# A change to a kernel

A Trainium2 kernel in raw Bass. Each change is traced through the code before it is run; then its result is given, and at the end why.

## The inputs

From the reference program:

~~~python
kernel_name = 'mk_conv_preact_d4_conv_nchw2048_r4_3a6150'
~~~

The reference program's inputs, by name, type and shape:

~~~text
x: float32 [4, 512, 16, 16]
L0_conv_w1: float32 [64, 512]
L0_conv_b1: float32 [64]
L0_conv_w2: float32 [64, 512]
L0_conv_b2: float32 [64]
L0_conv_w3: float32 [512, 512]
L0_conv_b3: float32 [512]
L0_conv_alpha: float32 [1]
L1_conv_conv_w: float32 [512, 512, 1, 9]
L1_conv_conv_b: float32 [512]
L1_conv_prelu_a: float32 []
L2_conv_w1: float32 [64, 512]
L2_conv_b1: float32 [64]
L2_conv_w2: float32 [64, 512]
L2_conv_b2: float32 [64]
L2_conv_w3: float32 [512, 512]
L2_conv_b3: float32 [512]
L2_conv_alpha: float32 [1]
L3_conv_W: float32 [512, 512, 9, 1]
L3_conv_b: float32 [512]
~~~

## The kernel

This version passes the check below.

~~~python
from contextlib import ExitStack
import concourse.bass as bass
from concourse import mybir
from concourse.alu_op_type import AluOpType as ALU
F32 = mybir.dt.float32
BF16 = mybir.dt.bfloat16
ACT = mybir.ActivationFunctionType
AX_X = mybir.AxisListType.X
P = 128
N = 4
C = 512
K = C // P
T = 16
POS = T * T
PC = POS // P
D = C // 8
G = 32
CG = C // G
COLS = N * T
NC = N * K
EPS = 1e-5
B12_0, B3_0, AL_0, CB_1, PA_1, B12_2, B3_2, AL_2, CB_3, NPAR = 0, 1, 5, 6, 10, 11, 12, 16, 17, 21
SETS = 2
PARTS = 3
PAIR = 2
PHASES = [(0, (0,), 0), (0, (0,), 1), (0, (1,), 0), (0, (2,), 0), (0, (1,), 1),
          (1, (0,), 0), (1, (1,), 0), (1, (2,), 0), (0, (2,), 1), (1, (0, 1, 2), 1)]
class NormSems:
    def __init__(self, sem, l):
        self.stats = sem(f"stats_ready{l}")
        self.mean = sem(f"mean_summed{l}")
        self.vadd = sem(f"set_variances_ready{l}")
        self.var = sem(f"var_summed{l}")
        self.gvar = sem(f"gvar_ready{l}")
        self.rstd = sem(f"rstd_ready{l}")
        self.done = sem(f"norm_ready{l}")
class AttentionSems:
    def __init__(self, sem, l):
        self.xn_ready = sem(f"xn_ready{l}")
        self.xnT_mm = sem(f"xnT_mm{l}")
        self.xnT_copied = sem(f"xnT_copied{l}")
        self.e_mm = sem(f"e_mm{l}")
        self.e_ready = sem(f"e_ready{l}")
        self.a_mm = sem(f"a_mm{l}")
        self.r_ready = sem(f"r_ready{l}")
        self.s_mm = sem(f"s_mm{l}")
        self.nmx_ready = sem(f"nmx_ready{l}")
        self.exp_done = sem(f"exp_done{l}")
        self.p_ready = sem(f"p_ready{l}")
        self.pt_mm = sem(f"pt_mm{l}")
        self.pt_copied = sem(f"pt_copied{l}")
        self.o_mm = sem(f"o_mm{l}")
        self.rx_done = sem(f"rx_done{l}")
        self.x_done = sem(f"x_done{l}")
        self.chain = sem(f"softmax_chain{l}")
class ScanSems:
    def __init__(self, sem, l):
        pairs = range(K // PAIR)
        self.w = sem(f"weight_parts_ready{l}")
        self.first = sem(f"first_state{l}")
        self.bias = sem(f"input_bias{l}")
        self.inb = [sem(f"inputs_ready{l}_{n}") for n in range(N)]
        self.y = [sem(f"products_done{l}_{u}") for u in pairs]
        self.terms = [sem(f"low_lin_ready{l}_{u}") for u in pairs]
        self.rest = [sem(f"state_rest_ready{l}_{u}") for u in pairs]
        self.state = [sem(f"state_ready{l}_{u}") for u in pairs]
        self.parts = [sem(f"state_parts_ready{l}_{u}") for u in pairs]
        self.taken = sem(f"state_taken{l}")
def preact_stack(nc, a):
    with ExitStack() as ctx:
        def sb(name, shape, dt=F32):
            return ctx.enter_context(nc.sbuf_tensor(name, shape, dt))
        def sem(name):
            return ctx.enter_context(nc.semaphore(name))
        bank = [ctx.enter_context(nc.psum_tensor(f"bank{b}", [P, 512], F32)) for b in range(8)]
        x0 = sb("x0", [P, N, K, POS])
        par = sb("par", [P, NPAR])
        ident = sb("ident", [P, P])
        gavg = sb("gavg", [P, P])
        w12 = {l: sb(f"w12_{l}", [P, K, 2 * D]) for l in (0, 2)}
        w3 = {l: sb(f"w3_{l}", [P, K, C]) for l in (0, 2)}
        wc = {l: sb(f"wc_{l}", [P, K, C]) for l in (1, 3)}
        w_parts = {l: sb(f"w_parts_{l}", [P, PARTS, K, C], BF16) for l in (1, 3)}
        xw = sb("xw", [P, T, K, COLS])
        xh = sb("xh", [P, T, K, COLS])
        st = sb("st", [P, NC, SETS, 3])
        svar = sb("svar", [P, NC, SETS])
        dev = sb("dev", [P, NC, SETS])
        dev2 = sb("dev2", [P, NC, SETS])
        vadd = sb("vadd", [P, NC, SETS])
        gmean = sb("gmean", [P, NC])
        gvar = sb("gvar", [P, NC])
        mhalf = sb("mhalf", [P, NC])
        rstd = sb("rstd", [P, NC])
        mr = sb("mr", [P, NC])
        xn = [sb(f"xn{s}", [P, K, POS]) for s in range(2)]
        xnT = sb("xnT", [P, PC, C])
        e1 = sb("e1", [D, POS])
        e2 = sb("e2", [D, POS])
        prob = sb("prob", [P, PC, POS])
        probT = sb("probT", [P, PC, POS])
        mx = sb("mx", [P, PC])
        nmx = sb("nmx", [P, PC])
        rsum = sb("rsum", [P, PC])
        rrec = sb("rrec", [P, PC])
        rel = sb("rel", [P, K, POS])
        rx = sb("rx", [P, K, POS])
        state = sb("state", [P, 2, K, COLS])
        inb = sb("inb", [P, T, K, COLS])
        low = sb("low", [P, K, COLS])
        lin = sb("lin", [P, K, COLS])
        rest = sb("rest", [P, K, COLS])
        s_parts = sb("s_parts", [P, 2, PARTS, K, COLS], BF16)
        negb = sb("negb", [P, K])
        bmr = sb("bmr", [P, NC])
        oma = sb("oma", [P, 1])
        s_x = [sem(f"x_loaded{n}") for n in range(N)]
        s_small = sem("small_loaded")
        s_w12 = {l: sem(f"w12_loaded{l}") for l in (0, 2)}
        s_w3 = {l: sem(f"w3_loaded{l}") for l in (0, 2)}
        s_wc = {l: sem(f"wc_loaded{l}") for l in (1, 3)}
        s_rest = {l: sem(f"weight_rest_ready{l}") for l in (1, 3)}
        s_mhalf = sem("mhalf_set")
        s_out = sem("out_stored")
        norm = [NormSems(sem, l) for l in range(4)]
        att = {l: AttentionSems(sem, l) for l in (0, 2)}
        scan = {l: ScanSems(sem, l) for l in (1, 3)}
        s_dve = sem("vector_chain")
        def image_in(l, n):
            if l == 0:
                return x0[:, n]
            return xw.rearrange("p w k (n h) -> p n k h w", n=N)[:, n]
        def image_out(l, n):
            dst = xw if l == 0 else xh
            return dst.rearrange("p t k (n j) -> p n k t j", n=N)[:, n]
        def norm_rounds(l):
            return [(0, K), (K, NC)] if l == 0 else [(0, NC)]
        def image_pairs(engine, l, image):
            if l == 0:
                for n in (0, 1):
                    image(n, n)
            with engine.Fori(1 if l == 0 else 0, N // 2) as pair:
                for h in range(2):
                    image(pair * 2 + h, h)
        block = ctx.enter_context(nc.Block())
        @block.sync
        def _(sp):
            sp.dma_start(x0[:, 0], a["x"][:, 0]).then_inc(s_x[0], 16)
            sp.dma_start(gavg[:], a["gavg"]).then_inc(s_small, 16)
            sp.dma_start(par[:], a["par"]).then_inc(s_small, 16)
            sp.dma_start(ident[:], a["ident"]).then_inc(s_small, 16)
            sp.dma_start(w3[0][:], a["w3_0"]).then_inc(s_w3[0], 16)
            for n in range(1, N):
                sp.dma_start(x0[:, n], a["x"][:, n]).then_inc(s_x[n], 16)
            sp.dma_start(wc[1][:], a["wc1"]).then_inc(s_wc[1], 16)
            sp.dma_start(w12[2][:], a["w12_2"]).then_inc(s_w12[2], 16)
            sp.dma_start(w3[2][:], a["w3_2"]).then_inc(s_w3[2], 16)
            sp.dma_start(wc[3][:], a["wc3"]).then_inc(s_wc[3], 16)
            with sp.Fori(0, T) as i:
                t = i * -1 + (T - 1)
                sp.wait_ge(scan[3].taken, i + T)
                sp.dma_start(a["out"][:, t], xh[:, t]).then_inc(s_out, 16)
            sp.wait_ge(s_out, 16 * T)
        @block.tensor
        def _(pe):
            def group_means(l, r):
                s = norm[l]
                c0, c1 = norm_rounds(l)[r]
                pe.wait_ge(s.stats, c1)
                if l == 0:
                    pe.wait_ge(s_small, 48)
                nc.tensor.matmul(bank[4][:, 0:(c1 - c0) * SETS], gavg[:], st[:, c0:c1, :, 1],
                                 start=True, stop=True).then_inc(s.mean, 1)
            def group_variances(l, r):
                s = norm[l]
                c0, c1 = norm_rounds(l)[r]
                pe.wait_ge(s.vadd, r + 1)
                nc.tensor.matmul(bank[5][:, 0:(c1 - c0) * SETS], gavg[:], vadd[:, c0:c1],
                                 start=True, stop=True).then_inc(s.var, 1)
            def attention(l):
                s = att[l]
                pe.wait_ge(s_w12[l], 16)
                def relu_branch(xn_s, m, done):
                    for k in range(K):
                        mm = nc.tensor.matmul(bank[2 + m // 2][:, m % 2 * POS:(m % 2 + 1) * POS],
                                              w3[l][:, k, m * P:(m + 1) * P], xn_s[:, k],
                                              start=(k == 0), stop=(k == K - 1))
                    if done:
                        mm.then_inc(s.a_mm, 1)
                def image(n, h):
                    other_norms = l == 0 and isinstance(n, int) and n == 0
                    for k in range(K):
                        pe.wait_ge(s.xn_ready, n * K + k + 1)
                        mm = nc.tensor.matmul(bank[1][:, 0:POS], w12[l][:, k], xn[h][:, k],
                                              start=(k == 0), stop=(k == K - 1))
                    mm.then_inc(s.e_mm, 1)
                    for pc in range(PC):
                        for k in range(K):
                            mm = nc.tensor.transpose(bank[6 + pc][:, k * P:(k + 1) * P],
                                                     xn[h][:, k, pc * P:(pc + 1) * P], ident[:])
                        mm.then_inc(s.xnT_mm, 1)
                    if isinstance(n, int) and n == 0 or l == 2:
                        pe.wait_ge(s_w3[l], 16)
                    relu_branch(xn[h], 0, False)
                    pe.wait_ge(s.e_ready, (n + 1) * 2)
                    for ic in range(PC):
                        mm = nc.tensor.matmul(bank[0][:, ic * POS:(ic + 1) * POS],
                                              e1[:, ic * P:(ic + 1) * P], e2[:], start=True, stop=True)
                    mm.then_inc(s.s_mm, 1)
                    if other_norms:
                        group_means(0, 1)
                    relu_branch(xn[h], 1, True)
                    if other_norms:
                        group_variances(0, 1)
                    relu_branch(xn[h], 2, False)
                    pe.wait_ge(s.p_ready, (n + 1) * PC)
                    for jc in range(PC):
                        for ic in range(PC):
                            mm = nc.tensor.transpose(bank[1 - jc][:, ic * P:(ic + 1) * P],
                                                     prob[:, ic, jc * P:(jc + 1) * P], ident[:])
                        mm.then_inc(s.pt_mm, 1)
                    relu_branch(xn[h], 3, True)
                    pe.wait_ge(s.xnT_copied, (n + 1) * PC)
                    pe.wait_ge(s.pt_copied, (n + 1) * PC)
                    for m in range(K):
                        for jc in range(PC):
                            mm = nc.tensor.matmul(bank[4 + m // 2][:, m % 2 * POS:(m % 2 + 1) * POS],
                                                  xnT[:, jc, m * P:(m + 1) * P], probT[:, jc],
                                                  start=(jc == 0), stop=(jc == PC - 1))
                        if m % 2:
                            mm.then_inc(s.o_mm, 1)
                        if m == 1:
                            pe.wait_ge(s.r_ready, (n + 1) * K)
                image_pairs(pe, l, image)
            def scan_layer(l):
                s = scan[l]
                pe.wait_ge(s.w, PARTS)
                def step(q, h):
                    seen = set()
                    for j, (u, parts, v) in enumerate(PHASES):
                        first = all(o[2] != v for o in PHASES[:j])
                        final = all(o[2] != v for o in PHASES[j + 1:])
                        todo = [(k, m, wp, part) for m in range(PAIR) for k in range(u * PAIR, (u + 1) * PAIR)
                                for wp in range(PARTS) for part in parts]
                        for n, (k, m, wp, part) in enumerate(todo):
                            if (u, part) not in seen:
                                pe.wait_ge(s.parts[u], q * PARTS + part + 1)
                                seen.add((u, part))
                            c = v * PAIR + m
                            mm = nc.tensor.matmul(
                                bank[(K // PAIR) * h + v][:, m * COLS:(m + 1) * COLS],
                                w_parts[l][:, wp, k, c * P:(c + 1) * P], s_parts[:, h, part, k],
                                start=first and n == 0, stop=final and n == len(todo) - 1, skip_group_check=True)
                        if final:
                            mm.then_inc(s.y[v], 1)
                with pe.Fori(0, T - 1) as i:
                    for h in range(2):
                        step(i * 2 + h, h)
            group_means(0, 0)
            group_variances(0, 0)
            attention(0)
            group_means(1, 0)
            group_variances(1, 0)
            scan_layer(1)
            group_means(2, 0)
            group_variances(2, 0)
            attention(2)
            group_means(3, 0)
            group_variances(3, 0)
            scan_layer(3)
        @block.scalar
        def _(act):
            act.dma_start(w12[0][:], a["w12_0"]).then_inc(s_w12[0], 16)
            def attention(l, b12, b3):
                s = att[l]
                def image(n, h):
                    act.wait_ge(s.e_mm, n + 1)
                    nc.scalar.activation(e1[:], bank[1][0:D, 0:POS], ACT.Relu,
                                         bias=par[0:D, b12:b12 + 1]).then_inc(s.e_ready, 1)
                    nc.scalar.activation(e2[:], bank[1][D:2 * D, 0:POS], ACT.Relu,
                                         bias=par[D:2 * D, b12:b12 + 1]).then_inc(s.e_ready, 1)
                    act.wait_ge(s.xnT_mm, n * PC + 1)
                    nc.scalar.copy(xnT[:, 0], bank[6][:]).then_inc(s.xnT_copied, 1)
                    act.wait_ge(s.nmx_ready, n + 1)
                    for ic in range(PC):
                        nc.scalar.activation(prob[:, ic], bank[0][:, ic * POS:(ic + 1) * POS], ACT.Exp,
                                             bias=nmx[:, ic:ic + 1], accum_out=rsum[:, ic:ic + 1])\
                            .then_inc(s.exp_done, 1)
                    for m in range(K):
                        if m == 0:
                            act.wait_ge(s.a_mm, n * 2 + 1)
                        if m == 2:
                            act.wait_ge(s.pt_mm, n * PC + 1)
                            nc.scalar.copy(probT[:, 0], bank[1][:, 0:POS]).then_inc(s.pt_copied, 1)
                            act.wait_ge(s.a_mm, n * 2 + 2)
                        nc.scalar.activation(rel[:, m], bank[2 + m // 2][:, m % 2 * POS:(m % 2 + 1) * POS],
                                             ACT.Relu, bias=par[:, b3 + m:b3 + m + 1]).then_inc(s.r_ready, 1)
                image_pairs(act, l, image)
            def scan_inputs(l, xr):
                act.wait_ge(scan[l].bias, 1)
                for n in (2, 3):
                    for k in range(K):
                        c = n * K + k
                        nc.scalar.activation(inb[:, 1:, k, n * T:(n + 1) * T], xr[:, 1:, k, n * T:(n + 1) * T],
                                             ACT.Identity, bias=bmr[:, c:c + 1], scale=rstd[:, c:c + 1])\
                            .then_inc(scan[l].inb[n], 1)
            act.wait_ge(s_small, 48)
            attention(0, B12_0, B3_0)
            scan_inputs(1, xw)
            attention(2, B12_2, B3_2)
            scan_inputs(3, xh)
        @block.vector
        def _(dve):
            chain = [0]
            def link(ins):
                chain[0] += 1
                ins.then_inc(s_dve, 1)
                dve.wait_ge(s_dve, chain[0])
            def image_stats(l, n, src):
                for k in range(K):
                    nc.vector.bn_stats(st[:, n * K + k].rearrange("p a b -> p (a b)"), src[:, k])\
                        .then_inc(norm[l].stats, 1)
            def set_variances(l, r):
                s = norm[l]
                c0, c1 = norm_rounds(l)[r]
                dve.wait_ge(s.stats, c1)
                nc.vector.tensor_scalar(svar[:, c0:c1], st[:, c0:c1, :, 2], SETS / POS, EPS, ALU.mult, ALU.add)\
                    .then_inc(s_dve, 1)
                chain[0] += 1
                dve.wait_ge(s.mean, r + 1)
                link(nc.vector.reduce_sum(gmean[:, c0:c1], bank[4][:, 0:(c1 - c0) * SETS]
                                          .rearrange("p (c s) -> p c s", s=SETS), AX_X))
                link(nc.vector.tensor_tensor(dev[:, c0:c1], st[:, c0:c1, :, 1],
                                             gmean[:, c0:c1].unsqueeze(2).to_broadcast([P, c1 - c0, SETS]),
                                             ALU.subtract))
                link(nc.vector.tensor_tensor(dev2[:, c0:c1], dev[:, c0:c1], dev[:, c0:c1], ALU.mult))
                nc.vector.tensor_tensor(vadd[:, c0:c1], svar[:, c0:c1], dev2[:, c0:c1], ALU.add)\
                    .then_inc(s.vadd, 1)
            def variances(l, r):
                s = norm[l]
                c0, c1 = norm_rounds(l)[r]
                dve.wait_ge(s.var, r + 1)
                nc.vector.reduce_sum(gvar[:, c0:c1], bank[5][:, 0:(c1 - c0) * SETS]
                                     .rearrange("p (c s) -> p c s", s=SETS), AX_X).then_inc(s.gvar, 1)
            def normalise_first(l):
                dve.wait_ge(norm[l].done, 1)
                for k in range(K):
                    dst = xn[0][:, k]
                    if l == 2:
                        dst = dst.rearrange("p (t j) -> p t j", t=T)
                    nc.vector.tensor_scalar(dst, image_in(l, 0)[:, k], rstd[:, k:k + 1], mr[:, k:k + 1],
                                            ALU.mult, ALU.subtract).then_inc(att[l].xn_ready, 1)
            def attention(l, alpha):
                s = att[l]
                def image(n, h):
                    other_norms = l == 0 and isinstance(n, int) and n == 0
                    dve.wait_ge(s.xnT_mm, n * PC + 2)
                    nc.vector.tensor_copy(xnT[:, 1], bank[7][:]).then_inc(s.xnT_copied, 1)
                    dve.wait_ge(s.s_mm, n + 1)
                    nc.vector.reduce_max(mx[:], bank[0][:].rearrange("p (c j) -> p c j", c=PC), AX_X)\
                        .then_inc(s.chain, 1)
                    dve.wait_ge(s.chain, n * 2 + 1)
                    nc.vector.tensor_scalar(nmx[:], mx[:], -1.0, None, ALU.mult).then_inc(s.nmx_ready, 1)
                    if other_norms:
                        set_variances(0, 1)
                    dve.wait_ge(s.exp_done, (n + 1) * PC)
                    nc.vector.reciprocal(rrec[:], rsum[:]).then_inc(s.chain, 1)
                    dve.wait_ge(s.chain, n * 2 + 2)
                    for ic in range(PC):
                        nc.vector.tensor_scalar(prob[:, ic], prob[:, ic], rrec[:, ic:ic + 1],
                                                par[:, alpha:alpha + 1], ALU.mult, ALU.mult)\
                            .then_inc(s.p_ready, 1)
                    if other_norms:
                        variances(0, 1)
                    def add_residual(m):
                        dve.wait_ge(s.r_ready, n * K + m + 1)
                        dst, r, x = rx[:, m], rel[:, m], image_in(l, n)[:, m]
                        if l == 2:
                            dst, r = (v.rearrange("p (t j) -> p t j", t=T) for v in (dst, r))
                        nc.vector.tensor_tensor(dst, r, x, ALU.add).then_inc(s.rx_done, 1)
                    add_residual(0)
                    add_residual(1)
                    dve.wait_ge(s.pt_mm, n * PC + 2)
                    nc.vector.tensor_copy(probT[:, 1], bank[0][:, 0:POS]).then_inc(s.pt_copied, 1)
                    add_residual(2)
                    add_residual(3)
                    for b in range(2):
                        dve.wait_ge(s.o_mm, n * 2 + b + 1)
                        for m in (2 * b, 2 * b + 1):
                            dve.wait_ge(s.rx_done, n * K + m + 1)
                            o, r = (v.rearrange("p (t j) -> p t j", t=T)
                                    for v in (bank[4 + b][:, m % 2 * POS:(m % 2 + 1) * POS], rx[:, m]))
                            nc.vector.tensor_tensor(image_out(l, n)[:, m], o, r, ALU.add).then_inc(s.x_done, 1)
                        for m in (2 * b, 2 * b + 1):
                            dve.wait_ge(s.x_done, n * K + m + 1)
                            nc.vector.bn_stats(st[:, n * K + m].rearrange("p a b -> p (a b)"),
                                               image_out(l, n)[:, m]).then_inc(norm[l + 1].stats, 1)
                image_pairs(dve, l, image)
            def scan_layer(l, xr, cb):
                s = scan[l]
                dve.wait_ge(norm[l].done, 1)
                def wide(v):
                    return v[:].rearrange("p (n k) -> p k n", n=N).unsqueeze(3).to_broadcast([P, K, N, T])
                x_0 = xr[:, 0].rearrange("p k (n j) -> p k n j", j=T)
                s_0 = state[:, 0].rearrange("p k (n j) -> p k n j", j=T)
                link(nc.vector.tensor_tensor(s_0, x_0, wide(rstd), ALU.mult))
                nc.vector.tensor_tensor(s_0, s_0, wide(mr), ALU.subtract).then_inc(s.first, 1)
                dve.wait_ge(s.first, 1)
                split = s_parts[:, 0]
                link(nc.vector.tensor_copy(split[:, 0], state[:, 0]))
                for u in range(K // PAIR):
                    dve.sem_inc(s.parts[u], 1)
                link(nc.vector.tensor_tensor(rest[:], state[:, 0], split[:, 0], ALU.subtract))
                link(nc.vector.tensor_copy(split[:, 1], rest[:]))
                for u in range(K // PAIR):
                    dve.sem_inc(s.parts[u], 1)
                link(nc.vector.tensor_tensor(split[:, 2], rest[:], split[:, 1], ALU.subtract))
                for u in range(K // PAIR):
                    dve.sem_inc(s.parts[u], 1)
                dve.wait_ge(s.bias, 1)
                for n in (0, 1):
                    for k in range(K):
                        c = n * K + k
                        nc.vector.tensor_scalar(inb[:, 1:, k, n * T:(n + 1) * T], xr[:, 1:, k, n * T:(n + 1) * T],
                                                rstd[:, c:c + 1], bmr[:, c:c + 1], ALU.mult, ALU.add)\
                            .then_inc(s.inb[n], 1)
                link(nc.vector.tensor_scalar(negb[:], par[:, cb:cb + K], -1.0, None, ALU.mult))
                def chunks(u):
                    return slice(u * PAIR, (u + 1) * PAIR)
                def product(u, h):
                    return bank[(K // PAIR) * h + u][:, 0:PAIR * COLS].rearrange("p (m c) -> p m c", m=PAIR)
                def relu_state(q, t, h, u):
                    dve.wait_ge(s.y[u], q + 1)
                    for k in range(u * PAIR, (u + 1) * PAIR):
                        last = nc.vector.scalar_tensor_tensor(
                            state[:, 1 - h, k], product(u, h)[:, k % PAIR], negb[:, k:k + 1], inb[:, t, k],
                            ALU.max, ALU.add)
                    last.then_inc(s.state[u], 1)
                    dve.wait_ge(s.state[u], q + 1)
                    nc.vector.tensor_copy(s_parts[:, 1 - h, 0, chunks(u)], state[:, 1 - h, chunks(u)])\
                        .then_inc(s.parts[u], 1)
                def prelu_low(q, t, h, u):
                    dve.wait_ge(s.y[u], q + 1)
                    nc.vector.tensor_tensor(low[:, chunks(u)], product(u, h),
                                            negb[:, chunks(u)].unsqueeze(2).to_broadcast([P, PAIR, COLS]),
                                            ALU.max).then_inc(s.terms[u], 1)
                def prelu_lin(q, t, h, u):
                    nc.vector.scalar_tensor_tensor(lin[:, chunks(u)], product(u, h), par[:, PA_1:PA_1 + 1],
                                                   inb[:, t, chunks(u)], ALU.mult, ALU.add)\
                        .then_inc(s.terms[u], 1)
                def prelu_first_part(q, t, h, u):
                    dve.wait_ge(s.terms[u], q * 2 + 2)
                    nc.vector.scalar_tensor_tensor(s_parts[:, 1 - h, 0, chunks(u)], low[:, chunks(u)], oma[:, 0:1],
                                                   lin[:, chunks(u)], ALU.mult, ALU.add).then_inc(s.parts[u], 1)
                def prelu_state(q, t, h, u):
                    nc.vector.scalar_tensor_tensor(state[:, 1 - h, chunks(u)], low[:, chunks(u)], oma[:, 0:1],
                                                   lin[:, chunks(u)], ALU.mult, ALU.add).then_inc(s.state[u], 1)
                def split_rest(q, t, h, u):
                    dve.wait_ge(s.parts[u], (q + 1) * PARTS + 1)
                    if l == 1:
                        dve.wait_ge(s.state[u], q + 1)
                    nc.vector.tensor_tensor(rest[:, chunks(u)], state[:, 1 - h, chunks(u)],
                                            s_parts[:, 1 - h, 0, chunks(u)], ALU.subtract).then_inc(s.rest[u], 1)
                def split_second(q, t, h, u):
                    dve.wait_ge(s.rest[u], q + 1)
                    nc.vector.tensor_copy(s_parts[:, 1 - h, 1, chunks(u)], rest[:, chunks(u)])\
                        .then_inc(s.parts[u], 1)
                def split_third(q, t, h, u):
                    dve.wait_ge(s.parts[u], (q + 1) * PARTS + 2)
                    nc.vector.tensor_tensor(s_parts[:, 1 - h, 2, chunks(u)], rest[:, chunks(u)],
                                            s_parts[:, 1 - h, 1, chunks(u)], ALU.subtract).then_inc(s.parts[u], 1)
                split = [(split_rest, 0), (split_second, 0), (split_third, 0),
                         (split_rest, 1), (split_second, 1), (split_third, 1)]
                stages = {
                    1: [(prelu_low, 0), (prelu_lin, 0), (prelu_first_part, 0), (prelu_state, 0),
                        (split_rest, 0), (prelu_low, 1), (split_second, 0), (prelu_lin, 1), (split_third, 0),
                        (prelu_first_part, 1), (prelu_state, 1)] + split[3:],
                    3: [(relu_state, 0)] + split[:3] + [(relu_state, 1)] + split[3:]}[l]
                def step(q, t, h):
                    if not (isinstance(q, int) and q == 0):
                        dve.wait_ge(s.taken, q)
                    for stage, u in stages:
                        stage(q, t, h, u)
                for n in range(N):
                    dve.wait_ge(s.inb[n], K)
                step(0, 1, 0)
                with dve.Fori(0, (T - 2) // 2) as i:
                    for h in range(2):
                        step(i * 2 + 1 + h, i * 2 + 2 + h, 1 - h)
                dve.wait_ge(s.taken, T - 1)
                step(T - 1, T - 2, 1)
                with dve.Fori(0, (T - 2) // 2) as i:
                    last = i * -2 + (T - 3)
                    for h in range(2):
                        step(i * 2 + T + h, last + -h, h)
            nc.vector.memset(mhalf[:], -0.5).then_inc(s_mhalf, 1)
            dve.wait_ge(s_x[0], 16)
            image_stats(0, 0, x0[:, 0])
            set_variances(0, 0)
            variances(0, 0)
            dve.wait_ge(s_x[1], 16)
            image_stats(0, 1, x0[:, 1])
            normalise_first(0)
            for n in range(2, N):
                dve.wait_ge(s_x[n], 16)
                image_stats(0, n, x0[:, n])
            dve.wait_ge(s_small, 48)
            nc.vector.tensor_scalar(oma[:], par[:, PA_1:PA_1 + 1], -1.0, 1.0, ALU.mult, ALU.add)\
                .then_inc(s_mhalf, 1)
            attention(0, AL_0)
            set_variances(1, 0)
            variances(1, 0)
            scan_layer(1, xw, CB_1)
            dve.wait_ge(scan[1].taken, 2 * T - 1)
            for n in range(N):
                image_stats(2, n, xw.rearrange("p w k (n h) -> p n k w h", n=N)[:, n])
            set_variances(2, 0)
            variances(2, 0)
            normalise_first(2)
            attention(2, AL_2)
            set_variances(3, 0)
            variances(3, 0)
            scan_layer(3, xh, CB_3)
        @block.gpsimd
        def _(pool):
            def inverse_std(l, r):
                s = norm[l]
                c0, c1 = norm_rounds(l)[r]
                pool.wait_ge(s.gvar, r + 1)
                nc.gpsimd.tensor_tensor(rstd[:, c0:c1], gvar[:, c0:c1], mhalf[:, c0:c1], ALU.pow).then_inc(s.rstd, 1)
                pool.wait_ge(s.rstd, r + 1)
                nc.gpsimd.tensor_tensor(mr[:, c0:c1], gmean[:, c0:c1], rstd[:, c0:c1], ALU.mult).then_inc(s.done, 1)
            def normalise_images(l):
                s = att[l]
                pool.wait_ge(norm[l].done, len(norm_rounds(l)))
                pool.wait_ge(s.xn_ready, K)
                def normalise(n, buf):
                    for k in range(K):
                        dst = xn[buf][:, k]
                        if l == 2:
                            dst = dst.rearrange("p (t j) -> p t j", t=T)
                        nc.gpsimd.tensor_scalar(dst, image_in(l, n)[:, k], rstd[:, n * K + k:n * K + k + 1],
                                                mr[:, n * K + k:n * K + k + 1], ALU.mult, ALU.subtract)\
                            .then_inc(s.xn_ready, 1)
                for n in range(1, N):
                    if n >= 2:
                        pool.wait_ge(s.a_mm, 2 * (n - 1))
                    normalise(n, n % 2)
            def split_weights(l):
                s = scan[l]
                pool.wait_ge(s_wc[l], 16)
                w = wc[l]
                nc.gpsimd.tensor_copy(w_parts[l][:, 0], w[:]).then_inc(s.w, 1)
                pool.wait_ge(s.w, 1)
                nc.gpsimd.tensor_tensor(w[:], w[:], w_parts[l][:, 0], ALU.subtract).then_inc(s_rest[l], 1)
                pool.wait_ge(s_rest[l], 1)
                nc.gpsimd.tensor_copy(w_parts[l][:, 1], w[:]).then_inc(s.w, 1)
                pool.wait_ge(s.w, 2)
                nc.gpsimd.tensor_tensor(w_parts[l][:, 2], w[:], w_parts[l][:, 1], ALU.subtract).then_inc(s.w, 1)
            def scan_layer(l, xr, cb):
                s = scan[l]
                pairs = range(K // PAIR)
                bias = par[:, cb:cb + K].unsqueeze(2).to_broadcast([P, K, COLS])
                pool.wait_ge(norm[l].done, 1)
                nc.gpsimd.tensor_tensor(bmr[:].rearrange("p (n k) -> p k n", n=N),
                                        par[:, cb:cb + K].unsqueeze(2).to_broadcast([P, K, N]),
                                        mr[:].rearrange("p (n k) -> p k n", n=N), ALU.subtract).then_inc(s.bias, 1)
                pool.wait_ge(s.first, 1)
                nc.gpsimd.tensor_tensor(inb[:, 0], state[:, 0], bias, ALU.add).then_inc(s.taken, 1)
                with pool.Fori(0, (T - 2) // 2) as i:
                    for h in range(2):
                        t = i * 2 + 1 + h
                        for u in pairs:
                            pool.wait_ge(s.state[u], t)
                        nc.gpsimd.tensor_tensor(inb[:, t], state[:, 1 - h], bias, ALU.add).then_inc(s.taken, 1)
                def add_state(j, t, h):
                    for u in pairs:
                        pool.wait_ge(s.state[u], j)
                    nc.gpsimd.tensor_tensor(xr[:, t], xr[:, t], state[:, h], ALU.add).then_inc(s.taken, 1)
                add_state(T - 1, T - 1, 1)
                with pool.Fori(0, (T - 2) // 2) as i:
                    last = i * -2 + (T - 2)
                    for h in range(2):
                        add_state(i * 2 + T + h, last + -h, h)
                add_state(2 * T - 2, 0, 0)
            pool.wait_ge(s_mhalf, 1)
            inverse_std(0, 0)
            inverse_std(0, 1)
            normalise_images(0)
            split_weights(1)
            inverse_std(1, 0)
            scan_layer(1, xw, CB_1)
            inverse_std(2, 0)
            normalise_images(2)
            split_weights(3)
            inverse_std(3, 0)
            scan_layer(3, xh, CB_3)
def kernel(**inputs):
    import numpy as np
    import concourse.bacc as bacc
    from concourse.bass_utils import run_bass_kernel_spmd
    def col(v):
        return np.asarray(v).reshape(K, P).T
    def weight(w):
        w = np.asarray(w)
        return np.ascontiguousarray(w.T.reshape(K, P, w.shape[0]).transpose(1, 0, 2))
    def whole(v):
        return np.repeat(np.asarray(v).reshape(1, 1), P, axis=0)
    i = {k: np.asarray(v) for k, v in inputs.items()}
    par = np.concatenate(
        [np.concatenate([i["L0_conv_b1"], i["L0_conv_b2"]])[:, None], col(i["L0_conv_b3"]), whole(i["L0_conv_alpha"]),
         col(i["L1_conv_conv_b"]), whole(i["L1_conv_prelu_a"]),
         np.concatenate([i["L2_conv_b1"], i["L2_conv_b2"]])[:, None], col(i["L2_conv_b3"]), whole(i["L2_conv_alpha"]),
         col(i["L3_conv_b"])], axis=1)
    group = np.arange(P) // CG
    arrays = {
        "x": np.ascontiguousarray(i["x"].reshape(N, K, P, T, T).transpose(2, 0, 1, 4, 3)).reshape(P, N, K, POS),
        "par": np.ascontiguousarray(par),
        "gavg": ((group[:, None] == group[None, :]) / (SETS * CG)).astype(np.float32),
        "ident": np.eye(P, dtype=np.float32),
        "w12_0": weight(np.concatenate([i["L0_conv_w1"], i["L0_conv_w2"]])),
        "w12_2": weight(np.concatenate([i["L2_conv_w1"], i["L2_conv_w2"]])),
        "w3_0": weight(i["L0_conv_w3"]),
        "w3_2": weight(i["L2_conv_w3"]),
        "wc1": weight(i["L1_conv_conv_w"][:, :, 0, i["L1_conv_conv_w"].shape[3] // 2]),
        "wc3": weight(i["L3_conv_W"][:, :, (i["L3_conv_W"].shape[2] - 1) // 2, 0]),
    }
    nc = bacc.Bacc("TRN2", target_bir_lowering=False, num_devices=1)
    aps = {k: nc.dram_tensor(f"in_{k}", v.shape, mybir.dt.from_np(v.dtype), kind="ExternalInput").ap()
           for k, v in arrays.items()}
    aps["out"] = nc.dram_tensor("result", (P, T, K, COLS), F32, kind="ExternalOutput").ap()
    preact_stack(nc, aps)
    r = run_bass_kernel_spmd(nc, [{f"in_{k}": v for k, v in arrays.items()}], core_ids=[0])
    out = r.results[0]["result"].reshape(P, T, K, N, T)
    return np.ascontiguousarray(out.transpose(3, 2, 0, 1, 4)).reshape(N, C, T, T)
~~~

## The check

Each version is built for the chip and then run in the instruction-level simulator with its race detector on. The run must end, and the outputs must be finite and agree with the reference within bounds. A version can fail by a data race, a semaphore race, a deadlock, NaN or inf, wrong values, a read of memory that it has not written, or a refusal by the build. The simulator fills memory that was never written with NaN and refuses most reads of bytes that still belong to an earlier tile. The race detector takes semaphore waits and drains, with what follows from them, as order. Queue order serves between TensorE's matmuls and transposes, except in the row-tile case below; on another engine it does not order a compute instruction's write after an earlier compute instruction's read, whatever the distance. It also counts as data races, when nothing orders them, two engines on one PSUM bank and 32-partition quadrant, reads included; two matmuls from different row tiles of one tiling mode into one bank and quadrant; and two Pool instructions in which different Q7 cores both read or both write the same 16 partitions, the cores being counted from each operand's start partition. A wait on an engine's compute instruction covers its earlier compute instructions. Most reads of SBUF or PSUM bytes last written under another tensor's name are refused, padding included.

## Change 1, to the kernel above

~~~diff
--- before.py
+++ after.py
@@ -33,6 +33,7 @@
         self.var = sem(f"var_summed{l}")
         self.gvar = sem(f"gvar_ready{l}")
         self.rstd = sem(f"rstd_ready{l}")
+        self.neg = sem(f"mean_negated{l}")
         self.done = sem(f"norm_ready{l}")
 class AttentionSems:
     def __init__(self, sem, l):
@@ -92,7 +93,9 @@
         gvar = sb("gvar", [P, NC])
         mhalf = sb("mhalf", [P, NC])
         rstd = sb("rstd", [P, NC])
-        mr = sb("mr", [P, NC])
+        gneg = sb("gneg", [P, NC])
+        nmr = sb("nmr", [P, NC])
+        warm = sb("warm", [P, 1])
         xn = [sb(f"xn{s}", [P, K, POS]) for s in range(2)]
         xnT = sb("xnT", [P, PC, C])
         e1 = sb("e1", [D, POS])
@@ -121,6 +124,7 @@
         s_wc = {l: sem(f"wc_loaded{l}") for l in (1, 3)}
         s_rest = {l: sem(f"weight_rest_ready{l}") for l in (1, 3)}
         s_mhalf = sem("mhalf_set")
+        s_warm = sem("warmed_up")
         s_out = sem("out_stored")
         norm = [NormSems(sem, l) for l in range(4)]
         att = {l: AttentionSems(sem, l) for l in (0, 2)}
@@ -135,13 +139,14 @@
             return dst.rearrange("p t k (n j) -> p n k t j", n=N)[:, n]
         def norm_rounds(l):
             return [(0, K), (K, NC)] if l == 0 else [(0, NC)]
-        def image_pairs(engine, l, image):
-            if l == 0:
-                for n in (0, 1):
-                    image(n, n)
-            with engine.Fori(1 if l == 0 else 0, N // 2) as pair:
-                for h in range(2):
-                    image(pair * 2 + h, h)
+        def std_rounds(l):
+            return [(0, K), (K, NC)] if l in (0, 2) else [(0, NC)]
+        def images(engine, image):
+            image(0, 0)
+            with engine.Fori(0, (N - 2) // 2) as pair:
+                image(pair * 2 + 1, 1)
+                image(pair * 2 + 2, 0)
+            image(N - 1, 1)
         block = ctx.enter_context(nc.Block())
         @block.sync
         def _(sp):
@@ -231,7 +236,7 @@
                             mm.then_inc(s.o_mm, 1)
                         if m == 1:
                             pe.wait_ge(s.r_ready, (n + 1) * K)
-                image_pairs(pe, l, image)
+                images(pe, image)
             def scan_layer(l):
                 s = scan[l]
                 pe.wait_ge(s.w, PARTS)
@@ -286,16 +291,30 @@
                         nc.scalar.activation(prob[:, ic], bank[0][:, ic * POS:(ic + 1) * POS], ACT.Exp,
                                              bias=nmx[:, ic:ic + 1], accum_out=rsum[:, ic:ic + 1])\
                             .then_inc(s.exp_done, 1)
+                    def normalise_next():
+                        act.wait_ge(norm[l].done, 2)
+                        for k in range(K):
+                            src, dst = image_in(l, n + 1)[:, k], xn[1 - h][:, k]
+                            if l == 2:
+                                dst = dst.rearrange("p (t j) -> p t j", t=T)
+                            c = (n + 1) * K + k
+                            nc.scalar.activation(dst, src, ACT.Identity, bias=nmr[:, bass.ds(c, 1)],
+                                                 scale=rstd[:, bass.ds(c, 1)]).then_inc(s.xn_ready, 1)
+                    static = isinstance(n, int)
                     for m in range(K):
                         if m == 0:
                             act.wait_ge(s.a_mm, n * 2 + 1)
                         if m == 2:
                             act.wait_ge(s.pt_mm, n * PC + 1)
                             nc.scalar.copy(probT[:, 0], bank[1][:, 0:POS]).then_inc(s.pt_copied, 1)
+                            if not static or n == 0 and l == 2:
+                                normalise_next()
                             act.wait_ge(s.a_mm, n * 2 + 2)
                         nc.scalar.activation(rel[:, m], bank[2 + m // 2][:, m % 2 * POS:(m % 2 + 1) * POS],
                                              ACT.Relu, bias=par[:, b3 + m:b3 + m + 1]).then_inc(s.r_ready, 1)
-                image_pairs(act, l, image)
+                    if static and n == 0 and l == 0:
+                        normalise_next()
+                images(act, image)
             def scan_inputs(l, xr):
                 act.wait_ge(scan[l].bias, 1)
                 for n in (2, 3):
@@ -304,6 +323,8 @@
                         nc.scalar.activation(inb[:, 1:, k, n * T:(n + 1) * T], xr[:, 1:, k, n * T:(n + 1) * T],
                                              ACT.Identity, bias=bmr[:, c:c + 1], scale=rstd[:, c:c + 1])\
                             .then_inc(scan[l].inb[n], 1)
+            act.wait_ge(s_mhalf, 1)
+            nc.scalar.activation(warm[:], mhalf[:, 0:1], ACT.Exp).then_inc(s_warm, 1)
             act.wait_ge(s_small, 48)
             attention(0, B12_0, B3_0)
             scan_inputs(1, xw)
@@ -336,6 +357,7 @@
                 link(nc.vector.tensor_tensor(dev2[:, c0:c1], dev[:, c0:c1], dev[:, c0:c1], ALU.mult))
                 nc.vector.tensor_tensor(vadd[:, c0:c1], svar[:, c0:c1], dev2[:, c0:c1], ALU.add)\
                     .then_inc(s.vadd, 1)
+                nc.vector.tensor_scalar(gneg[:, c0:c1], gmean[:, c0:c1], -1.0, None, ALU.mult).then_inc(s.neg, 1)
             def variances(l, r):
                 s = norm[l]
                 c0, c1 = norm_rounds(l)[r]
@@ -348,8 +370,8 @@
                     dst = xn[0][:, k]
                     if l == 2:
                         dst = dst.rearrange("p (t j) -> p t j", t=T)
-                    nc.vector.tensor_scalar(dst, image_in(l, 0)[:, k], rstd[:, k:k + 1], mr[:, k:k + 1],
-                                            ALU.mult, ALU.subtract).then_inc(att[l].xn_ready, 1)
+                    nc.vector.tensor_scalar(dst, image_in(l, 0)[:, k], rstd[:, k:k + 1], nmr[:, k:k + 1],
+                                            ALU.mult, ALU.add).then_inc(att[l].xn_ready, 1)
             def attention(l, alpha):
                 s = att[l]
                 def image(n, h):
@@ -395,7 +417,7 @@
                             dve.wait_ge(s.x_done, n * K + m + 1)
                             nc.vector.bn_stats(st[:, n * K + m].rearrange("p a b -> p (a b)"),
                                                image_out(l, n)[:, m]).then_inc(norm[l + 1].stats, 1)
-                image_pairs(dve, l, image)
+                images(dve, image)
             def scan_layer(l, xr, cb):
                 s = scan[l]
                 dve.wait_ge(norm[l].done, 1)
@@ -404,7 +426,7 @@
                 x_0 = xr[:, 0].rearrange("p k (n j) -> p k n j", j=T)
                 s_0 = state[:, 0].rearrange("p k (n j) -> p k n j", j=T)
                 link(nc.vector.tensor_tensor(s_0, x_0, wide(rstd), ALU.mult))
-                nc.vector.tensor_tensor(s_0, s_0, wide(mr), ALU.subtract).then_inc(s.first, 1)
+                nc.vector.tensor_tensor(s_0, s_0, wide(nmr), ALU.add).then_inc(s.first, 1)
                 dve.wait_ge(s.first, 1)
                 split = s_parts[:, 0]
                 link(nc.vector.tensor_copy(split[:, 0], state[:, 0]))
@@ -523,29 +545,17 @@
             scan_layer(3, xh, CB_3)
         @block.gpsimd
         def _(pool):
-            def inverse_std(l, r):
+            def inverse_std(l):
                 s = norm[l]
-                c0, c1 = norm_rounds(l)[r]
-                pool.wait_ge(s.gvar, r + 1)
-                nc.gpsimd.tensor_tensor(rstd[:, c0:c1], gvar[:, c0:c1], mhalf[:, c0:c1], ALU.pow).then_inc(s.rstd, 1)
-                pool.wait_ge(s.rstd, r + 1)
-                nc.gpsimd.tensor_tensor(mr[:, c0:c1], gmean[:, c0:c1], rstd[:, c0:c1], ALU.mult).then_inc(s.done, 1)
-            def normalise_images(l):
-                s = att[l]
-                pool.wait_ge(norm[l].done, len(norm_rounds(l)))
-                pool.wait_ge(s.xn_ready, K)
-                def normalise(n, buf):
-                    for k in range(K):
-                        dst = xn[buf][:, k]
-                        if l == 2:
-                            dst = dst.rearrange("p (t j) -> p t j", t=T)
-                        nc.gpsimd.tensor_scalar(dst, image_in(l, n)[:, k], rstd[:, n * K + k:n * K + k + 1],
-                                                mr[:, n * K + k:n * K + k + 1], ALU.mult, ALU.subtract)\
-                            .then_inc(s.xn_ready, 1)
-                for n in range(1, N):
-                    if n >= 2:
-                        pool.wait_ge(s.a_mm, 2 * (n - 1))
-                    normalise(n, n % 2)
+                for i, (c0, c1) in enumerate(std_rounds(l)):
+                    r = min(i + 1, len(norm_rounds(l)))
+                    pool.wait_ge(s.gvar, r)
+                    nc.gpsimd.tensor_tensor(rstd[:, c0:c1], gvar[:, c0:c1], mhalf[:, c0:c1], ALU.pow)\
+                        .then_inc(s.rstd, 1)
+                    pool.wait_ge(s.neg, r)
+                    pool.wait_ge(s.rstd, i + 1)
+                    nc.gpsimd.tensor_tensor(nmr[:, c0:c1], gneg[:, c0:c1], rstd[:, c0:c1], ALU.mult)\
+                        .then_inc(s.done, 1)
             def split_weights(l):
                 s = scan[l]
                 pool.wait_ge(s_wc[l], 16)
@@ -563,8 +573,8 @@
                 bias = par[:, cb:cb + K].unsqueeze(2).to_broadcast([P, K, COLS])
                 pool.wait_ge(norm[l].done, 1)
                 nc.gpsimd.tensor_tensor(bmr[:].rearrange("p (n k) -> p k n", n=N),
-                                        par[:, cb:cb + K].unsqueeze(2).to_broadcast([P, K, N]),
-                                        mr[:].rearrange("p (n k) -> p k n", n=N), ALU.subtract).then_inc(s.bias, 1)
+                                        nmr[:].rearrange("p (n k) -> p k n", n=N),
+                                        par[:, cb:cb + K].unsqueeze(2).to_broadcast([P, K, N]), ALU.add).then_inc(s.bias, 1)
                 pool.wait_ge(s.first, 1)
                 nc.gpsimd.tensor_tensor(inb[:, 0], state[:, 0], bias, ALU.add).then_inc(s.taken, 1)
                 with pool.Fori(0, (T - 2) // 2) as i:
@@ -584,16 +594,13 @@
                         add_state(i * 2 + T + h, last + -h, h)
                 add_state(2 * T - 2, 0, 0)
             pool.wait_ge(s_mhalf, 1)
-            inverse_std(0, 0)
-            inverse_std(0, 1)
-            normalise_images(0)
+            inverse_std(0)
             split_weights(1)
-            inverse_std(1, 0)
+            inverse_std(1)
             scan_layer(1, xw, CB_1)
-            inverse_std(2, 0)
-            normalise_images(2)
+            inverse_std(2)
             split_weights(3)
-            inverse_std(3, 0)
+            inverse_std(3)
             scan_layer(3, xh, CB_3)
 def kernel(**inputs):
     import numpy as np
~~~

### Trace

1. The hunks, in order.
 - `NormSems` gains `neg`; `mr` gives way to `gneg`, `nmr` and `warm`; `s_warm` is added.
 - `image_pairs` becomes `images`: static image 0, one loop trip for images 1 and 2, static image 3, with buffers 0,1,0,1. `std_rounds` splits the rstd work of layers 0 and 2.
 - PE, ACT and DVE call `images`. ACT gains `normalise_next`, writing `xn[1 - h]` and incrementing `xn_ready`. ACT also gains a dummy Exp into `warm`.
 - DVE writes `gneg`; `normalise_first` and the scan's first state add `nmr`.
 - Pool loses `normalise_images`. `inverse_std` now produces `nmr` from `gneg`, and `bmr` becomes `nmr + par`.

2. Arithmetic. Formerly `mr = gmean*rstd` was subtracted; now `gneg = -gmean`, `nmr = gneg*rstd`, and it is added. Negation is exact, so `x*rstd + nmr` equals the old value up to rounding. `bmr` was `par - mr` and is now `nmr + par`. No read of `mr` remains: `normalise_first`, `s_0`, `bmr` and the normaliser all name `nmr`. Values agree.

3. Rounds of `inverse_std`. Layer 0: i=0 waits `gvar` 1, `neg` 1, `rstd` 1; i=1 waits `gvar` 2, `neg` 2, `rstd` 2. `done` reaches 2. Layer 2: r is 1 both times, since `norm_rounds(2)` has one entry, and DVE has then produced all 16 columns; `done` reaches 2. Layers 1 and 3: one round, `done` 1, which is what both scan layers wait for. `normalise_first` waits `done` 1 and reads columns 0:4, written by round 0; Pool's round 1 touches 4:16 only. The Trainium skill's GPSIMD page says consecutive Pool instructions are no barrier between cores; the pow-to-multiply dependence carries `pool.wait_ge(s.rstd, i + 1)`. Closed.

4. Is `gneg` safe? It reads `gmean`, whose write was linked by `dve.wait_ge(s_dve, chain[0])`, and two more links follow. Pool waits `neg` for r. The layer 1 rewrite of `gneg` must follow Pool's layer 0 reads: ACT waits `done` 2, then feeds `xn_ready`, PE, and DVE through `s_mm` of image 1. The layer 2 rewrite follows DVE's own wait on `norm[1].done`. The layer 3 rewrite follows the layer 2 `done` 2 by the same path through ACT. The next write of `gmean` on DVE comes after waits on later DVE increments, so it follows the `gneg` read. Closed.

5. Rewrites of `rstd` and `nmr`. Layer 1's pow waits `gvar`, which lies behind all of attention; ACT's reads for images 1 to 3 reached PE by `xn_ready`, hence DVE. Layer 2's pow lies behind DVE's wait on `s.inb[n]` for n=2,3, which covers ACT's `rstd` and `bmr` reads, and behind DVE's own reads of `nmr`. Layer 3 matches layer 1. `bmr` is read by ACT only inside `scan_inputs`, and its rewrite lies beyond them. Closed.

6. `xn_ready` now has two producers. Could an ACT increment meet a wait meant for DVE's first four? Layer 0: ACT's first call comes after `act.wait_ge(s.a_mm, n * 2 + 2)` of image 0; layer 2: after `pt_mm` of image 0. PE issued both after its wait for `xn_ready` 4, so all four DVE increments landed before. Image 1 waits 5..8, image 2 waits 9..12, image 3 waits 13..16, all from ACT. ACT calls in images 0, 1, 2: 12 increments, total 16. Image 3 is static with n=3, so both conditions are false. Closed.

7. Buffers. During image n, ACT writes `xn[(n+1)%2]`, last read by PE in image n-1.
 - n=1: writes `xn[0]`, after `a_mm` 3; image 0's last branch increments it to 2.
 - n=2: writes `xn[1]`, after `a_mm` 5; image 1 ended at 4.
 - Layer 0, n=0: `xn[1]` is fresh. Layer 2, n=0: layer 0's image 3 gave `a_mm` 8, which ACT waited for.
 - PE's transposes and first products on that buffer precede the awaited matmul in the PE queue, and PE matmuls complete in program order, as the Trainium skill's TensorE page states.
 - DVE's layer 2 write of `xn[0]` follows layer 0's image 2 reads through `o_mm`.
 Closed.

8. Source bytes. ACT reads `x0[:, n+1]` with no `s_x` wait. `norm[0].done` 2 comes through Pool, `gvar`, PE and DVE, which waited all `s_x[n]`. In layer 2, `xw` comes from Pool's `add_state`; DVE's `scan[1].taken` wait, the stats and Pool's later `done` cover it. Layer 2 writes `xh`, so `xw` stays intact. The layer 2 source is `[P,16,16]` and the destination is rearranged to match.

9. Deadlock? Layer 0, image 0: ACT completes all four `rel` tiles, then waits `done` 2. That needs `group_means(0,1)` and `group_variances(0,1)` on PE and `set_variances`/`variances` on DVE, all inside image 0 and needing only `exp_done` and earlier ACT work. Layer 2, image 0 waits `done` 2 before `rel[:,2]`, but Pool needs only `gvar` 1 and `neg` 1, already issued. In images 1 and 2 `done` is already 2. PE reaches image n+1's `xn_ready` wait after image n's `r_ready`, which ACT gives without needing PE's image n+1. Pool's earlier `split_weights` waits only a load. No cycle.

10. The new loop. PE waits such as `s.e_ready, (n + 1) * 2` are linear in n: n=1 gives 4, n=2 gives 6, n=3 gives 8. DVE's `s.chain` values are 1,2 / 3,4 / 5,6 / 7,8. `w3[0]` is awaited in static image 0. `other_norms` fires once, outside the loop, so the static `chain` count stays right.

11. PSUM with a delayed ACT. In image 1 ACT still holds bank 3 unread while normalising. PE does not write bank 2 or 3 again until `s.r_ready, (n + 1) * K`. Bank 1 was copied and `pt_copied` sent before the new work. Bank 6 is protected by `xnT_copied`. Closed.

12. The warm-up. `mhalf` is written by the memset and `s_mhalf` reaches 1. The second increment (`oma`) comes after DVE waits on later DVE instructions, so it cannot stand in for the first. `warm` is never read and `s_warm` never awaited, which is harmless. Its bias is left at the default; whether that needs a prepared constant is not printed.

13. Legality. ACT Identity with `[P,1]` scale and bias is used already in `scan_inputs`; here they have register offsets through `bass.ds(c, 1)`, with c = `(n+1)*K + k`, at most 15 of 16 columns. Register-indexed tensor operands appear in the old DVE loops; register-indexed scale and bias operands are new, and the Trainium skill does not say that they are refused. Semaphores grow by five to roughly 120, under the 256 on the core, of which some are reserved. SBUF grows by well under 1 KiB.

14. Weighing. No race, cycle or wrong value was found. The riskiest new access is ACT's write to `xn[1 - h]`, closed by `act.wait_ge(s.a_mm, n * 2 + 1)`; the shared `xn_ready` is closed by PE's order. The remaining doubt is the builder's handling of dynamic scale and bias operands. The forecast is a pass.

Verdict before the run: it passes the check (chance of passing: 88 in 100).

### Result

The version deadlocked.

~~~text
DeadlockException: Deadlock detected!
simulate(): machine quiescent with 64 timeline(s) still parked — deadlock:
  core 0 I-1244: parked on SemWait { wait: SyncWait { sync_type: semaphore, id: 151, ant_name: Some("e_mm0"), wait_mode: sem_ge_imm, wait_value: Some(3), wait_reg: None }, receive_overhead_ns: 8 }
  core 0 I-1511: parked on SemWait { wait: SyncWait { sync_type: semaphore, id: 149, ant_name: Some("xnT_mm0"), wait_mode: sem_ge_imm, wait_value: Some(6), wait_reg: None }, receive_overhead_ns: 7 }
[cut]
~~~

## Trying a fix

The message parks ACT (I-1244) on `e_mm0` at 3 and DVE (I-1511) on `xnT_mm0` at 6: both are in layer 0's image 2, past image 1. The shown waits are immediates with `wait_reg: None`, so the one-trip `Fori(0, (N - 2) // 2)` likely hands out a plain integer. Then `static` is true for n=1, and `if not static or n == 0 and l == 2:` skips `normalise_next`. `xn_ready` stops at 4 from DVE plus 4 from ACT's image 0. PE's line is cut; it likely waits there for 9, before image 2's `e_mm`. Images 1 and 2 need the call whatever type n has, in both attention layers. The shared condition is the place; changing the loop would leave the type test.

~~~diff
--- before.py
+++ after.py
@@ -308,5 +308,5 @@
                             act.wait_ge(s.pt_mm, n * PC + 1)
                             nc.scalar.copy(probT[:, 0], bank[1][:, 0:POS]).then_inc(s.pt_copied, 1)
-                            if not static or n == 0 and l == 2:
+                            if not static or 0 < n < N - 1 or n == 0 and l == 2:
                                 normalise_next()
                             act.wait_ge(s.a_mm, n * 2 + 2)
~~~

Images 1 and 2 now normalise their successors, so `xn_ready` climbs 8, 12, 16 in each attention layer; image 3 still skips the call. A register-valued n never reaches the comparison. The newly run writes to `xn[1 - h]` follow `a_mm` 3 and 5, after PE's last reads of those buffers, and `done` is already 2. Layers 1 to 3 have not been shown to run, so a hidden fault there is the main risk. Chance of passing: 91 in 100.

The patched version passed the check.

The pass bears out that the index was a plain integer: for any other type, `not static` already held, and the patched line would emit the same program. PE's wait for 9 was inferred, and the pass fits it. Layers 1 to 3 now run in the check; the patched version was not run on a chip. The patch cures the fault and gives up nothing. Flags passed from `images` would also serve.

## Why change 1 failed

The rule comes from the code and the message: the instructions that a program needs must not hang on the Python type of an index when a builder loop may hand out either type. Before the change, Pool's `for n in range(1, N):` emitted the normalising for images 1 to 3 with no type test. The one-trip `Fori(1, 2)` of layer 0 already existed, but its type tests also required n == 0. A chip would be harmed too, since the instructions are absent from the program.

The trace in hindsight. Step 6 went wrong: "ACT calls in images 0, 1, 2: 12 increments, total 16". It assumed that the index inside `Fori` is not a Python int, without evaluating `not static` for n = 1 and n = 2 under both types.

Steps 7, 9 and 11 rest on the same assumption. So do step 5, where it lets ACT's reads for images 2 and 3 reach PE by `xn_ready`, and step 14, where it calls the shared `xn_ready` closed. "No cycle" in step 9 missed that the hang is not a cycle but a missing producer. Step 1 counted one loop trip and step 10 computed the waits for n = 2 correctly, but neither asked what index a one-trip loop hands back. Step 13 placed its doubt on register offsets, while the message points to constant indices; its claim that the scale and bias operands have register offsets here is false, and step 14 repeats that doubt.

The printed bounds showed a range of one trip, and the new condition gave "is an int" a meaning beyond image 0. That was enough to recount under both types. What `Fori` hands back for one trip is not printed in the kernel or the change, so the failure itself needed knowledge of the builder. Step 10's claim about `other_norms` holds under either type.

To carry over. When a change uses `isinstance(n, int)` to decide which images in a builder loop emit a producer, evaluate the trip count and recount the semaphore with the index as a plain integer as well, above all when the loop has one trip.
